# A change to a kernel

A Trainium2 kernel in Tile for eight cores. Each change is traced through the code before it is run; then its result is given, and at the end why.

## The inputs

From the reference program:

~~~python
kernel_name = 'mk_adj_preln_d2_adj_r2_2b9f6e'
~~~

The reference program's inputs, by name, type and shape, before any split over the cores:

~~~text
x: bfloat16 [3327, 256]
adj: bfloat16 [3327, 3327]
L0_gnn_W_sa: bfloat16 [256, 256]
L0_gnn_a_sa: bfloat16 [1, 512]
L0_gnn_W_gcnb: bfloat16 [256, 256]
L0_gnn_b_gcnb: bfloat16 [256]
L0_gnn_Wa: bfloat16 [1, 512]
L0_gnn_ba: bfloat16 [1]
L0_gnn_Wb: bfloat16 [1, 512]
L0_gnn_bb: bfloat16 [1]
L1_gnn_W: bfloat16 [256, 256]
L1_gnn_b: bfloat16 [256]
~~~

## The kernel

This version passes the check below.

~~~python
from contextlib import ExitStack
from concourse import mybir
import concourse.bass as bass
from concourse.libnrt import PhysicalAddress
from concourse.masks import make_identity
from concourse.replica_groups import get_dma_mask_from_physical, logical_to_physical_core_id
BF = mybir.dt.bfloat16
F32 = mybir.dt.float32
U16 = mybir.dt.uint16
ALU = mybir.AluOpType
ACT = mybir.ActivationFunctionType
N = 3327
D = 256
R = 416
HX = 262
CH = [(0, 128), (128, 128), (256, 128), (384, 32)]
H1 = 256
W2 = R - H1
EPS = 1e-5
BIG = 32768.0
def input_shard_spec():
    return {}
def kernel(tc, ins, outs):
    with tc.sbuf_pool(name="sb", bufs=1) as sb, tc.psum_pool(name="ps", bufs=1) as ps, tc.manual_schedule():
        def group(name, w):
            return [sb.tile([128, 8, w], BF, name=f"{name}{c}", tag=f"{name}{c}") for c in range(3)] + [
                sb.tile([128, 2, w], BF, name=f"{name}3", tag=f"{name}3")]
        hg, h2g = group("hg", HX), group("h2g", D)
        og = [sb.tile([n, 8, D], BF, name=f"og{c}", tag=f"og{c}") for c, (o, n) in enumerate(CH)]
        with ExitStack() as stack:
            pid = body(tc, ins, outs, sb, ps, stack, hg, h2g, og)
        out = outs[0]
        sp, act = tc.nc.sync, tc.nc.scalar
        with tc.If(pid == 0):
            for c, (o, n) in enumerate(CH):
                sp.dma_start(out=out[0:7 * R, :].rearrange("(r l) f -> l r f", l=R)[o:o + n], in_=og[c][:, 0:7, :])
                act.dma_start(out=out[2911 + o:2911 + o + n, :], in_=og[c][:, 7, :])
def to_rank0(tc, cc, dsts, srcs, sems, done):
    for arm in tc.SwitchCoreId([mybir.EngineType.Pool], n=512):
        rank = arm.logical % 8
        target = logical_to_physical_core_id(arm.logical - rank, arm.node_id_4)
        pa = PhysicalAddress.from_phys(target, node_id=arm.node_id_4)
        mask = get_dma_mask_from_physical(int(arm) % 128, target)
        for dst, src, sem in zip(dsts, srcs, sems):
            cc.remote_dma(dst[:, rank, :], src, remote_sem=sem, local_sem=done, pid=pa.pnc, routing_id=pa.rid,
                          dma_engine_mask=mask)
        if rank == 0:
            inc = sum(bin(get_dma_mask_from_physical(logical_to_physical_core_id(arm.logical + r, arm.node_id_4),
                                                     target)).count("1") for r in range(8))
            for dst, sem in zip(dsts, sems):
                cc.wait_inc(sem, inc, acquire=[dst[:]])
        cc.wait_inc(done, bin(mask).count("1") * len(srcs), acquire_for_writing=srcs, block_collective=True)
def body(tc, ins, outs, sb, ps, stack, hg, h2g, og):
    nc = tc.nc
    x, adj = ins["x"], ins["adj"]
    pe, dve, act, pool, sp = nc.tensor, nc.vector, nc.scalar, nc.gpsimd, nc.sync
    def S(shape, dt, name, tag=None):
        return sb.tile(shape, dt, name=name, tag=tag or name)
    def P(shape, dt, tag, bufs=1):
        return ps.tile(shape, dt, name=f"p_{tag}", tag=tag, bufs=bufs)
    def TR(shape, dt=F32):
        return P(shape, dt, "tr", 3)
    pid = sp.partition_id()
    base = nc.s_assert_within(sp.snap(pid * R - (pid + 1) // 8), 0, N - R,
                               skip_runtime_bounds_check_because="pid is in range(8)")
    rows = S([12, 128], BF, "rows")
    act.dma_start(out=rows[0:4, :], in_=ins["L0_gnn_a_sa"][0, :].rearrange("(q p) -> q p", p=128))
    wsa = S([128, 2, D], BF, "wsa")
    act.dma_start(out=wsa[:], in_=ins["L0_gnn_W_sa"].rearrange("(k p) o -> p k o", p=128))
    act.dma_start(out=rows[4:8, :], in_=ins["L0_gnn_Wa"][0, :].rearrange("(q p) -> q p", p=128))
    act.dma_start(out=rows[8:12, :], in_=ins["L0_gnn_Wb"][0, :].rearrange("(q p) -> q p", p=128))
    dum = S([1, 1], F32, "dum")
    dve.memset(dum[:], 0.0)
    act.activation(dum[:], dum[:], ACT.Exp)
    xo = S([128, 4, D], BF, "xo")
    sp.dma_start(out=xo[:, 0, :], in_=x[bass.ds(base, 128), :])
    sp.dma_start(out=xo[:, 1:3, :], in_=x[bass.ds(base + 128, 256), :].rearrange("(c p) f -> p c f", p=128))
    sp.dma_start(out=xo[:32, 3, :], in_=x[bass.ds(base + 384, 32), :])
    A = [S([104, 4, 832], BF, f"A{b}") for b in range(4)]
    pool.memset(A[3][:, :, R:R + 1], 0.0)
    def load_adj(b):
        segs = [(0, 832 * b, 832)] if b < 3 else [(0, 2496, 416), (417, 2912, 415)]
        for o, s, n in segs:
            sp.dma_start(out=A[b][:, :, o:o + n],
                         in_=adj[bass.ds(base, R), s:s + n].rearrange("(c p) f -> p c f", p=104))
    load_adj(0)
    load_adj(1)
    wb = S([128, 2, 258], BF, "wb")
    brow = S([128, 258], BF, "brow")
    pool.memset(brow[:], 0.0)
    w1 = S([128, 2, D], BF, "w1")
    b1row = S([128, D], BF, "b1row")
    pool.memset(b1row[:], 0.0)
    def late_loads():
        load_adj(2)
        load_adj(3)
        sp.dma_start(out=wb[:, :, 0:D], in_=ins["L0_gnn_W_gcnb"].rearrange("(k p) o -> p k o", p=128))
        sp.dma_start(out=brow[0:1, 0:D], in_=ins["L0_gnn_b_gcnb"][:].rearrange("(a f) -> a f", a=1))
        sp.dma_start(out=brow[0:1, D:D + 1], in_=ins["L0_gnn_ba"][:].rearrange("(a f) -> a f", a=1))
        sp.dma_start(out=brow[0:1, D + 1:D + 2], in_=ins["L0_gnn_bb"][:].rearrange("(a f) -> a f", a=1))
        sp.dma_start(out=w1[:], in_=ins["L1_gnn_W"].rearrange("(k p) o -> p k o", p=128))
        sp.dma_start(out=b1row[0:1, :], in_=ins["L1_gnn_b"][:].rearrange("(a f) -> a f", a=1))
    zz = S([128, 512], BF, "zz")
    pool.memset(zz[:], 0.0)
    ident = S([128, 128], BF, "ident")
    make_identity(nc, ident[:])
    identf = S([128, 128], F32, "identf")
    make_identity(nc, identf[:])
    ones = S([128, 128], BF, "ones")
    pool.memset(ones[:], 1.0)
    onesf = S([128, 1], F32, "onesf")
    pool.memset(onesf[:], 1.0)
    mhalf = S([128, 4], F32, "mhalf")
    pool.memset(mhalf[:], -0.5)
    one_row = S([128, 128], BF, "one_row")
    pool.memset(one_row[:], 0.0)
    pool.memset(one_row[0:1, :], 1.0)
    hx = S([128, 4, HX], BF, "hx")
    pool.memset(hx[:, :, D:D + 2], 1.0)
    cc = stack.enter_context(
        tc.collective(replica_groups=[list(range(8))], shared_outs=[t[:] for t in hg + h2g + og], sems=13))
    def zero_bank(t):
        pe.matmul(t, zz[:, 0:128], zz[:], start=True, stop=False, skip_group_check=True)
    bank = {}
    for t in ("A1", "A2", "E2"):
        bank[t] = P([128, 512], F32, t)
    def warm(n):
        for _ in range(n):
            pe.matmul(bank["E2"][:], zz[:, 0:128], zz[:], start=False, stop=False, skip_group_check=True)
    zero_bank(bank["E2"][:])
    warm(1)
    rt = TR([128, 12], BF)
    pe.transpose(rt[:], rows[:], ident[:12, :12])
    rc = S([128, 12], BF, "rc")
    dve.tensor_copy(rc[:], rt[:])
    wT = S([128, 2, D], BF, "wT")
    wtp = TR([128, 2, D], BF)
    for oc in range(2):
        for k in range(2):
            pe.transpose(wtp[:, oc, k * 128:(k + 1) * 128], wsa[:, k, oc * 128:(oc + 1) * 128], ident[:])
    dve.tensor_copy(wT[:], wtp[:])
    abc = S([128, 4, 128], BF, "abc")
    act.copy(abc[:], rc[:, 0:4].unsqueeze(2).to_broadcast([128, 4, 128]))
    vps = TR([128, 2, D])
    for s in range(2):
        for oc in range(2):
            pe.matmul(vps[:, s, :], abc[:, 2 * s + oc, :], wT[:, oc, :], start=(oc == 0), stop=(oc == 1))
    for t in ("A1", "A2"):
        zero_bank(bank[t][:])
    warm(4)
    vbc = S([128, 2, D], F32, "vbc")
    act.copy(vbc[:], vps[:])
    xn = S([128, 4, D], F32, "xn")
    scr = S([128, D], F32, "scr")
    st = S([128, 4, 6], F32, "st")
    mv = S([128, 4, 2], F32, "mv")
    dve.memset(mv[:], 1.0)
    rstd = S([128, 4], F32, "rstd")
    nmr = S([128, 4], F32, "nmr")
    sl = S([128, 4], F32, "sl")
    dve.memset(sl[:], 0.0)
    sr = S([128, 4], F32, "sr")
    ve = S([128, 4], F32, "ve")
    def stats(cs):
        bstats(cs)
        astats(cs)
    def bstats(cs):
        for c in cs:
            n = CH[c][1]
            dve.bn_stats(st[:n, c, :], xo[:n, c, :])
    def astats(cs):
        for c in cs:
            n = CH[c][1]
            dve.bn_aggr(mv[:n, c, :], st[:n, c, :])
        lo, hi = cs[0], cs[-1] + 1
        dve.tensor_scalar(ve[:, lo:hi], mv[:, lo:hi, 1], EPS, None, op0=ALU.add)
        pool.tensor_tensor(rstd[:, lo:hi], ve[:, lo:hi], mhalf[:, lo:hi], op=ALU.pow)
    def shift(lo, hi):
        dve.scalar_tensor_tensor(nmr[:, lo:hi], mv[:, lo:hi, 0], -1.0, rstd[:, lo:hi], op0=ALU.mult, op1=ALU.mult)
    def normed(c, eng):
        n = CH[c][1]
        cs = slice(c, c + 1)
        eng.tensor_scalar(xn[:n, c, :], xo[:n, c, :], rstd[:n, cs], nmr[:n, cs], op0=ALU.mult, op1=ALU.add)
    def relu1(c):
        n = CH[c][1]
        cs = slice(c, c + 1)
        act.activation(hx[:n, c, 0:D], xo[:n, c, :], ACT.Relu, bias=nmr[:n, cs], scale=rstd[:n, cs])
    def right_score(c):
        n = CH[c][1]
        cs = slice(c, c + 1)
        dve.scalar_tensor_tensor(scr[:n, :], xn[:n, c, :], 0.0, vbc[:n, 1, :], op0=ALU.max, op1=ALU.mult,
                                 accum_out=sr[:n, cs])
    def right_score_out(c):
        n = CH[c][1]
        cs = slice(c, c + 1)
        dve.tensor_scalar(hx[:n, c, D + 2:D + 4].bitcast(F32), sr[:n, cs], -0.99, None, op0=ALU.mult)
        act.activation(hx[:n, c, D + 4:D + 6].bitcast(F32), sr[:n, cs], ACT.Exp, scale=-0.01)
    def left_score(c):
        n = CH[c][1]
        dve.scalar_tensor_tensor(scr[:n, :], xn[:n, c, :], 0.0, vbc[:n, 0, :], op0=ALU.max, op1=ALU.mult,
                                 accum_out=sl[:n, c:c + 1])
    def bcast(cc, dst, src, c, sem):
        if c < 3:
            inc = cc.remote_dma_broadcast_einops(dst[c][:].bitcast(U16), src[:, c, :].bitcast(U16), remote_sem=sem,
                                                 repeat="R p f -> S p R f")
        else:
            inc = cc.remote_dma_broadcast_einops(dst[3][:].bitcast(U16).rearrange("p t f -> p (t f)"),
                                                 src[:32, 3, :].bitcast(U16),
                                                 remote_sem=sem, repeat="R (t p) f -> S (R p) (t f)",
                                                 sizes=dict(t=2))
        cc.wait_inc(sem, inc, acquire=[dst[c][:]])
    sems = cc.sems
    wg = S([128, 2, 2], BF, "wg")
    def gate_weights():
        dve.tensor_copy(wb[:, :, D], rc[:, 4:6])
        dve.tensor_copy(wb[:, :, D + 1], rc[:, 8:10])
        dve.tensor_copy(wg[:, :, 0], rc[:, 6:8])
        dve.tensor_copy(wg[:, :, 1], rc[:, 10:12])
    prs = {}
    for b in range(4):
        for c in range(3):
            prs[(b, c)] = [(2 * b, c), (2 * b + 1, c)]
    prs[(None, 3)] = [(0, 3), (1, 3)]
    Ar = S([104, 4, 2, 8, 16], BF, "Ar")
    def gather_rem(b):
        src = A[b][:].rearrange("i c (r l) -> i c r l", l=R)
        for t in range(2):
            lo = 384 + 16 * t
            pool.tensor_copy(Ar[:, :, t, 2 * b:2 * b + 2, :], src[:, :, :, lo:lo + 16])
    adjT, mT = {}, {}
    seq = [(b, c) for c in range(3) for b in range(2)] + [(b, c) for b in (2, 3) for c in range(3)] + [(None, 3)]
    tps = {}
    def transp(p):
        key = seq[p]
        b = key[0]
        tp = TR([128, 2, 512], BF)
        for k, (r, c) in enumerate(prs[key]):
            for ci in range(4):
                if c < 3:
                    off = (r % 2) * R + c * 128
                    src = A[b][:, ci, off:off + 128]
                else:
                    src = Ar[:, ci, r, :, :].rearrange("i r l -> i (r l)")
                pe.transpose(tp[:, k, ci * 104:(ci + 1) * 104], src, ident[:104, :104])
        tps[p] = tp
    def evac(p, eng):
        at = S([128, 2, R], BF, f"adjT{p}")
        if eng is act:
            act.copy(at[:], tps[p][:, :, 0:R])
        else:
            dve.tensor_copy(at[:], tps[p][:, :, 0:R])
        adjT[seq[p]] = at
    def mask(p):
        mt = S([128, 2, R], BF, f"mT{p}")
        dve.tensor_scalar(mt[:], adjT[seq[p]][:], 0.0, -BIG, op0=ALU.is_equal, op1=ALU.mult)
        mT[seq[p]] = mt
    cu = S([128, 4], F32, "cu")
    sln = S([128, R], F32, "sln")
    def left_rows():
        slp = P([128, 512], F32, "E10")
        for c, (o, n) in enumerate(CH):
            pe.matmul(slp[:, o:o + n], sl[:n, c:c + 1].to_broadcast([n, 128]), identf[:n, :n], start=True, stop=True)
        act.mul(sln[:], slp[:, 0:R], -0.99)
        act.activation(cu[:], sl[:], ACT.Exp, scale=0.01)
    hT = S([128, 2, R], BF, "hT")
    def own_hT():
        tp = TR([128, 2, 512], BF)
        for d in range(2):
            for c, (o, n) in enumerate(CH):
                pe.transpose(tp[:, d, o:o + n], hx[:n, c, d * 128:(d + 1) * 128], ident[:n, :n])
        act.copy(hT[:], tp[:, :, 0:R])
    after_sends = S([32, 1], F32, "after_sends")
    stats([0])
    stats([1, 2])
    transp(0)
    transp(2)
    shift(0, 1)
    normed(0, dve)
    relu1(0)
    stats([3])
    right_score(0)
    right_score_out(0)
    shift(1, 3)
    bcast(cc, hg, hx, 0, sems[0])
    normed(1, pool)
    relu1(1)
    evac(0, act)
    left_score(0)
    shift(3, 4)
    right_score(1)
    normed(2, pool)
    right_score_out(1)
    relu1(2)
    bcast(cc, hg, hx, 1, sems[1])
    transp(4)
    warm(2)
    left_score(1)
    normed(3, pool)
    right_score(2)
    evac(2, act)
    right_score_out(2)
    relu1(3)
    bcast(cc, hg, hx, 2, sems[2])
    left_score(2)
    right_score(3)
    left_score(3)
    right_score_out(3)
    bcast(cc, hg, hx, 3, sems[3])
    sp.dma_start(out=after_sends[:], in_=hx[0:32, 3, D + 4:D + 6].bitcast(F32))
    late_loads()
    transp(1)
    warm(2)
    evac(1, dve)
    left_rows()
    evac(4, act)
    mask(0)
    transp(3)
    warm(2)
    gather_rem(0)
    mask(1)
    gather_rem(1)
    evac(3, dve)
    hv = [S([128, 8, 258], BF, f"hv{c}") for c in range(3)] + [S([128, 2, 258], BF, "hv3")]
    A1 = bank["A1"][:].rearrange("p (d n) -> p d n", d=2)
    A2 = bank["A2"][:, 0:2 * W2].rearrange("p (d n) -> p d n", d=2)
    E1 = [P([128, 512], F32, f"E1{c}") for c in range(2)]
    E2 = bank["E2"][:, 0:2 * W2].rearrange("p (d n) -> p d n", d=2)
    T2 = bank["A2"][:, 2 * W2:3 * W2]
    e1, e2 = {}, {}
    ws = {}
    NF = 8
    ef = {}
    def scores(s, lo, n):
        key = seq[s]
        w = sb.tile([128, 2, R], F32, name="w", tag="w", bufs=3)[:, :, 0:n]
        for k, (r, c) in enumerate(prs[key]):
            dve.scalar_tensor_tensor(w[:, k, :], sln[:, lo:lo + n], hg[c][:, r, D + 2:D + 4].bitcast(F32),
                                     mT[key][:, k, lo:lo + n], op0=ALU.add, op1=ALU.min)
        ws[(s, lo)] = w
    def scores1(s):
        scores(s, 0, R if s < NF else H1)
    def weights1(s):
        if s < NF:
            if s % 4 == 0:
                ef[s // 4] = S([128, 4, 2, R], BF, f"ef{s // 4}", f"A{s // 4}")
            e = ef[s // 4][:, s % 4, :, :]
            act.activation(e, ws[(s, 0)], ACT.Exp)
            e1[s], e2[s] = e[:, :, 0:H1], e[:, :, H1:R]
        else:
            e = sb.tile([128, 2, H1], BF, name="e1", tag="e1", bufs=4)
            act.activation(e[:], ws[(s, 0)], ACT.Exp)
            e1[s] = e
    def weights2(s):
        e = sb.tile([128, 2, W2], BF, name="e2", tag="e2", bufs=5)
        act.activation(e[:], ws[(s, H1)], ACT.Exp)
        e2[s] = e
    def values(s):
        for r, c in prs[seq[s]]:
            pool.tensor_scalar(hv[c][:, r, :], hg[c][:, r, 0:258], hg[c][:, r, D + 4:D + 6].bitcast(F32), 1.0,
                               op0=ALU.mult, op1=ALU.mult)
    def agg_a(s, dst, lo, n):
        key = seq[s]
        for k, (r, c) in enumerate(prs[key]):
            for d in range(2):
                pe.matmul(dst[:, d, :], hg[c][:, r, d * 128:(d + 1) * 128], adjT[key][:, k, lo:lo + n],
                          start=False, stop=False, skip_group_check=True)
    def agg_e1(s):
        for k, (r, c) in enumerate(prs[seq[s]]):
            for i in range(2):
                pe.matmul(E1[i][:, 0:258], e1[s][:, k, i * 128:(i + 1) * 128], hv[c][:, r, :],
                          start=(s == 0 and k == 0), stop=(s == 12 and k == 1))
    def agg_e2(s):
        for k, (r, c) in enumerate(prs[seq[s]]):
            for d in range(2):
                pe.matmul(E2[:, d, :], hv[c][:, r, d * 128:(d + 1) * 128], e2[s][:, k, :],
                          start=False, stop=False, skip_group_check=True)
    def sum_e2(ss):
        g = 0
        for s in ss:
            for k, (r, c) in enumerate(prs[seq[s]]):
                pe.matmul(T2[32 * g:32 * g + 1, :], hv[c][:, r, D:D + 1], e2[s][:, k, :],
                          start=False, stop=False, skip_group_check=True, tile_position=(0, 32 * g))
                g += 1
    AT = S([128, 2, R], BF, "AT")
    x05 = S([128, 4, D], F32, "x05")
    t1 = S([128, 4, D], F32, "t1")
    g = S([128, 4, 2], F32, "g")
    pool.memset(g[:], 0.5)
    ET = S([128, 2, R], BF, "ET")
    x1 = S([128, 4, D], F32, "x1")
    y = S([128, 4, D], F32, "y")
    h2 = S([128, 4, D], BF, "h2")
    st2 = S([128, 4, 6], F32, "st2")
    mv2 = S([128, 4, 2], F32, "mv2")
    pool.memset(mv2[:], 1.0)
    rs2 = S([128, 4], F32, "rs2")
    ca = S([128, 4], F32, "ca")
    gate_weights()
    def gcn_branch(c):
        o, n = CH[c]
        xb = TR([128, 258])
        for d in range(2):
            pe.matmul(xb[:n, :], AT[:, d, o:o + n], wb[:, d, :], start=(d == 0), stop=False, skip_group_check=True)
        pe.matmul(xb[:n, :], one_row[:, :n], brow[:], start=False, stop=False, skip_group_check=True)
        for d in range(2):
            pe.matmul(xb[:n, D:D + 2], hT[:, d, o:o + n], wg[:, d, :], start=False, stop=(d == 1),
                      skip_group_check=True)
        act.activation(g[:n, c, :], xb[:n, D:D + 2], ACT.Tanh, scale=0.5)
        dve.tensor_scalar(g[:n, c, :], g[:n, c, :], 0.5, 0.5, op0=ALU.mult, op1=ALU.add)
        dve.tensor_scalar(t1[:n, c, :], xb[:n, 0:D], g[:n, c, 1:2], None, op0=ALU.mult)
    def gate(lo, hi, total):
        dve.scalar_tensor_tensor(ca[:, lo:hi], cu[:, lo:hi], EPS, total, op0=ALU.mult, op1=ALU.add)
        dve.reciprocal(ca[:, lo:hi], ca[:, lo:hi])
        dve.tensor_tensor(ca[:, lo:hi], g[:, lo:hi, 0], ca[:, lo:hi], op=ALU.mult)
    def attn_branch(c):
        o, n = CH[c]
        cs = slice(c, c + 1)
        xa = TR([128, D])
        for d in range(2):
            pe.matmul(xa[:n, :], ET[:, d, o:o + n], wsa[:, d, :], start=(d == 0), stop=(d == 1))
        dve.scalar_tensor_tensor(y[:n, c, :], xa[:n, :], ca[:n, cs], t1[:n, c, :], op0=ALU.mult, op1=ALU.add)
        act.activation(y[:n, c, :], y[:n, c, :], ACT.Tanh, scale=0.5)
    def residual(c):
        n = CH[c][1]
        dve.scalar_tensor_tensor(x1[:n, c, :], y[:n, c, :], 0.5, x05[:n, c, :], op0=ALU.mult, op1=ALU.add)
        dve.bn_stats(st2[:n, c, :], x1[:n, c, :])
    def norm2(lo, hi):
        for c in range(lo, hi):
            n = CH[c][1]
            dve.bn_aggr(mv2[:n, c, :], st2[:n, c, :])
        dve.tensor_scalar(ve[:, lo:hi], mv2[:, lo:hi, 1], EPS, None, op0=ALU.add)
        pool.tensor_tensor(rs2[:, lo:hi], ve[:, lo:hi], mhalf[:, lo:hi], op=ALU.pow)
        for c in range(lo, hi):
            n = CH[c][1]
            dve.tensor_scalar(y[:n, c, :], x1[:n, c, :], mv2[:n, c, 0:1], 0.0, op0=ALU.subtract, op1=ALU.max)
    def norm2_apply(lo, hi):
        for c in range(lo, hi):
            n = CH[c][1]
            act.mul(h2[:n, c, :], y[:n, c, :], rs2[:n, c:c + 1])
            bcast(cc, h2g, h2, c, sems[4 + c])
    LAG = 3
    late_t = {3: 6, 4: 7, 5: 8, 6: 9, 7: 10, 8: 11, 9: 12}
    for s in range(13):
        scores1(s)
        if s == 0:
            transp(5)
            evac(5, act)
        if s + 2 < 13:
            mask(s + 2)
        if s in (5, 8):
            gather_rem(2 if s == 5 else 3)
        values(s)
        agg_a(s, A1, 0, H1)
        if s in late_t:
            transp(late_t[s])
        if s == 12:
            act.copy(AT[:, :, 0:H1], A1)
        if s >= 1:
            weights1(s - 1)
        if s in late_t:
            evac(late_t[s], act)
        if s == 2:
            own_hT()
        if s >= LAG:
            agg_e1(s - LAG)
    msum = [S([128, 2, R], BF, f"msum{i}") for i in range(3)]
    def mask_sum(acc, eng, terms):
        first, second = (mT[seq[i]] for i in terms[:2])
        eng.tensor_tensor(msum[acc][:], first[:], second[:], op=ALU.add)
        for i in terms[2:]:
            mask_add(acc, i, eng)
    def mask_add(acc, i, eng=dve):
        eng.tensor_tensor(msum[acc][:], msum[acc][:], mT[seq[i]][:], op=ALU.add)
    mask_sum(1, dve, (5, 6))
    mask_sum(2, dve, (7, 8))
    mask_add(1, 9)
    mask_add(2, 10)
    weights1(12)
    agg_e1(10)
    agg_a(0, A2, H1, W2)
    gcn_branch(0)
    agg_e1(11)
    gcn_branch(1)
    agg_a(1, A2, H1, W2)
    agg_e1(12)
    pool.tensor_scalar(x05[:, 0:2, :], xo[:, 0:2, :], 0.5, 1.0, op0=ALU.add, op1=ALU.mult)
    t2s = S([128, 256], F32, "t2s")
    pool.memset(t2s[:], 1.0)
    pool.tensor_scalar(x05[:, 2:3, :], xo[:, 2:3, :], 0.5, 1.0, op0=ALU.add, op1=ALU.mult)
    pool.tensor_scalar(x05[:32, 3:4, :], xo[:32, 3:4, :], 0.5, 1.0, op0=ALU.add, op1=ALU.mult)
    mask_sum(0, pool, (0, 1, 2, 3, 4))
    esb = S([128, 2, D], BF, "esb")
    act.copy(esb[:, 0, :], E1[0][:, 0:D])
    act.copy(esb[:, 1, :], E1[1][:, 0:D])
    for c in range(2):
        gate(c, c + 1, E1[c][:, D:D + 1])
    for c in range(2):
        for s in range(2 + 3 * c, 5 + c):
            agg_a(s, A2, H1, W2)
        tp = TR([128, 2, 128], BF)
        for d in range(2):
            pe.transpose(tp[:, d, :], esb[:, c, d * 128:(d + 1) * 128], ident[:])
        if c == 0:
            act.copy(ET[:, :, 0:128], tp[:])
        else:
            dve.tensor_copy(ET[:, :, 128:256], tp[:])
    scores(8, H1, W2)
    for s in range(6, 8):
        agg_a(s, A2, H1, W2)
    attn_branch(0)
    attn_branch(1)
    weights2(8)
    for s in range(8, 13):
        agg_a(s, A2, H1, W2)
    act.copy(AT[:, :, H1:R], A2)
    residual(0)
    residual(1)
    norm2(0, 2)
    scores(9, H1, W2)
    scores(10, H1, W2)
    weights2(9)
    for s in range(0, 4):
        agg_e2(s)
    norm2_apply(0, 2)
    weights2(10)
    scores(11, H1, W2)
    scores(12, H1, W2)
    weights2(11)
    weights2(12)
    mask_add(1, 11)
    for s in range(4, 13):
        agg_e2(s)
        if s == 7:
            gcn_branch(2)
            gcn_branch(3)
        if s == 10:
            for q in range(0, 13, 2):
                sum_e2(range(q, min(q + 2, 13)))
    dve.tensor_copy(t2s[:, 0:W2], T2)
    act.copy(ET[:, :, H1:R], E2)
    mask_add(2, 12)
    CT = S([128, 2, R], BF, "CT")
    ob = S([128, 4, D], BF, "ob")
    PART = [(0, 128), (128, 256), (256, R)]
    Cb = [P([128, 512], F32, t) for t in ("A1", "E10", "E11")]
    C = [Cb[i][:, 0:2 * (hi - lo)].rearrange("p (d n) -> p d n", d=2) for i, (lo, hi) in enumerate(PART)]
    seq2 = [(b, c) for c in range(3) for b in range(4)] + [(None, 3)]
    def agg2(parts, lo_s, hi_s):
        for s in range(lo_s, hi_s):
            for k, (r, c) in enumerate(prs[seq2[s]]):
                for d in range(2):
                    for i in parts:
                        lo, hi = PART[i]
                        pe.matmul(C[i][:, d, :], h2g[c][:, r, d * 128:(d + 1) * 128], adjT[seq2[s]][:, k, lo:hi],
                                  start=(s == 0 and k == 0 and d == 0), stop=False, skip_group_check=True)
    def own2(c):
        o, n = CH[c]
        i = min(c, 2)
        for d in range(2):
            pe.matmul(C[i][:, d, o - PART[i][0]:o - PART[i][0] + n], h2[:n, c, d * 128:(d + 1) * 128],
                      dg[:n, o:o + n], start=False, stop=False, skip_group_check=True)
    tcol = TR([128, 2])
    for i in range(2):
        pe.matmul(tcol[:, i:i + 1], t2s[:, i * 128:(i + 1) * 128], onesf[:], start=True, stop=True)
    gate(2, 4, tcol[:])
    agg2([0, 1], 0, 1)
    attn_branch(2)
    attn_branch(3)
    residual(2)
    norm2(2, 3)
    residual(3)
    norm2(3, 4)
    agg2([0, 1], 1, 8)
    norm2_apply(2, 3)
    norm2_apply(3, 4)
    who = nc.partition_id(engines=[mybir.EngineType.SP, mybir.EngineType.Activation])
    deg = S([128, R], F32, "deg")
    dinv = S([128, R], F32, "dinv")
    dg = S([128, R], BF, "dg")
    degp = TR([128, R])
    dve.tensor_tensor(msum[1][:], msum[1][:], msum[2][:], op=ALU.add)
    for m in range(2):
        for k in range(2):
            pe.matmul(degp[:], ones[:], msum[m][:, k, :], start=(m == 0 and k == 0), stop=(m == 1 and k == 1))
    dve.tensor_scalar(deg[:], degp[:], 1.0 / BIG, 26.0 * 128.0, op0=ALU.mult, op1=ALU.add)
    dve.tensor_scalar(deg[:], deg[:], 1.0, None, op0=ALU.max)
    dve.scalar_tensor_tensor(dg[:, 0:384].rearrange("p (c n) -> p c n", c=3),
                             deg[:, 0:384].rearrange("p (c n) -> p c n", c=3), 1.0,
                             ident[:].unsqueeze(1).to_broadcast([128, 3, 128]), op0=ALU.add, op1=ALU.mult)
    dve.scalar_tensor_tensor(dg[:32, 384:R], deg[:32, 384:R], 1.0, ident[:32, :32], op0=ALU.add, op1=ALU.mult)
    dve.reciprocal(dinv[:], deg[:])
    agg2([2], 0, 8)
    def finish(i):
        lo, hi = PART[i]
        dve.tensor_tensor(CT[:, :, lo:hi], C[i], dinv[:, lo:hi].unsqueeze(1).to_broadcast([128, 2, hi - lo]),
                          op=ALU.mult)
    zps = {}
    def bias(c):
        n = CH[c][1]
        zps[c] = TR([128, D])
        pe.matmul(zps[c][:n, :], one_row[:, :n], b1row[:], start=True, stop=False)
    def outputs(c):
        o, n = CH[c]
        zp = zps[c]
        for d in range(2):
            pe.matmul(zp[:n, :], CT[:, d, o:o + n], w1[:, d, :], start=False, stop=(d == 1))
        dve.scalar_tensor_tensor(ob[:n, c, :], zp[:n, :], 0.0, x1[:n, c, :], op0=ALU.max, op1=ALU.add)
    agg2([0], 8, 12)
    own2(0)
    agg2([0], 12, 13)
    finish(0)
    bias(0)
    agg2([1], 8, 11)
    outputs(0)
    own2(1)
    agg2([1], 11, 13)
    finish(1)
    bias(1)
    agg2([2], 8, 10)
    outputs(1)
    bias(2)
    bias(3)
    own2(2)
    own2(3)
    agg2([2], 10, 13)
    finish(2)
    outputs(2)
    outputs(3)
    to_rank0(tc, cc, og, [ob[:n, c, :] for c, (o, n) in enumerate(CH)], sems[8:12], sems[12])
    return who
~~~

## The check

Each version is built for the chip and then run in the instruction-level simulator with its race detector on. The run must end, and the outputs must be finite and agree with the reference within bounds. A version can fail by a data race, a semaphore race, a deadlock, NaN or inf, wrong values, a read of memory that it has not written, or a refusal by the build. The simulator fills memory that was never written with NaN and refuses most reads of bytes that still belong to an earlier tile. Tile gives a tile its slot at its first write; tiles of one tag take their slots in the order in which the code first writes them, while other ready work may be reordered; a deadlock over slots is found when the kernel is built.

## Change 1, to the kernel above

~~~diff
--- before.py
+++ after.py
@@ -63,12 +63,11 @@
     pid = sp.partition_id()
     base = nc.s_assert_within(sp.snap(pid * R - (pid + 1) // 8), 0, N - R,
                                skip_runtime_bounds_check_because="pid is in range(8)")
-    rows = S([12, 128], BF, "rows")
-    act.dma_start(out=rows[0:4, :], in_=ins["L0_gnn_a_sa"][0, :].rearrange("(q p) -> q p", p=128))
+    rows = S([4, 128], BF, "rows")
+    act.dma_start(out=rows[:], in_=ins["L0_gnn_a_sa"][0, :].rearrange("(q p) -> q p", p=128))
     wsa = S([128, 2, D], BF, "wsa")
     act.dma_start(out=wsa[:], in_=ins["L0_gnn_W_sa"].rearrange("(k p) o -> p k o", p=128))
-    act.dma_start(out=rows[4:8, :], in_=ins["L0_gnn_Wa"][0, :].rearrange("(q p) -> q p", p=128))
-    act.dma_start(out=rows[8:12, :], in_=ins["L0_gnn_Wb"][0, :].rearrange("(q p) -> q p", p=128))
+    grows = S([8, 128], BF, "grows")
     dum = S([1, 1], F32, "dum")
     dve.memset(dum[:], 0.0)
     act.activation(dum[:], dum[:], ACT.Exp)
@@ -94,6 +93,8 @@
     def late_loads():
         load_adj(2)
         load_adj(3)
+        sp.dma_start(out=grows[0:4, :], in_=ins["L0_gnn_Wa"][0, :].rearrange("(q p) -> q p", p=128))
+        sp.dma_start(out=grows[4:8, :], in_=ins["L0_gnn_Wb"][0, :].rearrange("(q p) -> q p", p=128))
         sp.dma_start(out=wb[:, :, 0:D], in_=ins["L0_gnn_W_gcnb"].rearrange("(k p) o -> p k o", p=128))
         sp.dma_start(out=brow[0:1, 0:D], in_=ins["L0_gnn_b_gcnb"][:].rearrange("(a f) -> a f", a=1))
         sp.dma_start(out=brow[0:1, D:D + 1], in_=ins["L0_gnn_ba"][:].rearrange("(a f) -> a f", a=1))
@@ -129,76 +130,64 @@
             pe.matmul(bank["E2"][:], zz[:, 0:128], zz[:], start=False, stop=False, skip_group_check=True)
     zero_bank(bank["E2"][:])
     warm(1)
-    rt = TR([128, 12], BF)
-    pe.transpose(rt[:], rows[:], ident[:12, :12])
-    rc = S([128, 12], BF, "rc")
+    rt = TR([128, 4], BF)
+    pe.transpose(rt[:], rows[:], ident[:4, :4])
+    rc = S([128, 4], BF, "rc")
     dve.tensor_copy(rc[:], rt[:])
     wT = S([128, 2, D], BF, "wT")
     wtp = TR([128, 2, D], BF)
     for oc in range(2):
         for k in range(2):
             pe.transpose(wtp[:, oc, k * 128:(k + 1) * 128], wsa[:, k, oc * 128:(oc + 1) * 128], ident[:])
-    dve.tensor_copy(wT[:], wtp[:])
-    abc = S([128, 4, 128], BF, "abc")
-    act.copy(abc[:], rc[:, 0:4].unsqueeze(2).to_broadcast([128, 4, 128]))
     vps = TR([128, 2, D])
-    for s in range(2):
+    for s in (1, 0):
         for oc in range(2):
-            pe.matmul(vps[:, s, :], abc[:, 2 * s + oc, :], wT[:, oc, :], start=(oc == 0), stop=(oc == 1))
+            q = 2 * s + oc
+            pe.matmul(vps[:, s, :], rc[:, q:q + 1].to_broadcast([128, 128]), wT[:, oc, :],
+                      start=(oc == 0), stop=(oc == 1))
     for t in ("A1", "A2"):
         zero_bank(bank[t][:])
     warm(4)
     vbc = S([128, 2, D], F32, "vbc")
-    act.copy(vbc[:], vps[:])
-    xn = S([128, 4, D], F32, "xn")
+    vsum = S([128, 2], F32, "vsum")
     scr = S([128, D], F32, "scr")
     st = S([128, 4, 6], F32, "st")
     mv = S([128, 4, 2], F32, "mv")
     dve.memset(mv[:], 1.0)
     rstd = S([128, 4], F32, "rstd")
     nmr = S([128, 4], F32, "nmr")
-    sl = S([128, 4], F32, "sl")
-    dve.memset(sl[:], 0.0)
-    sr = S([128, 4], F32, "sr")
+    acc = S([128, 2, 4], F32, "acc")
+    dve.memset(acc[:], 0.0)
+    mvs = S([128, 2, 4], F32, "mvs")
+    slq = S([128, 4], F32, "slq")
     ve = S([128, 4], F32, "ve")
-    def stats(cs):
-        bstats(cs)
-        astats(cs)
-    def bstats(cs):
-        for c in cs:
-            n = CH[c][1]
-            dve.bn_stats(st[:n, c, :], xo[:n, c, :])
-    def astats(cs):
-        for c in cs:
+    def bstats(c):
+        n = CH[c][1]
+        dve.bn_stats(st[:n, c, :], xo[:n, c, :])
+    def astats(lo, hi):
+        for c in range(lo, hi):
             n = CH[c][1]
             dve.bn_aggr(mv[:n, c, :], st[:n, c, :])
-        lo, hi = cs[0], cs[-1] + 1
         dve.tensor_scalar(ve[:, lo:hi], mv[:, lo:hi, 1], EPS, None, op0=ALU.add)
         pool.tensor_tensor(rstd[:, lo:hi], ve[:, lo:hi], mhalf[:, lo:hi], op=ALU.pow)
     def shift(lo, hi):
         dve.scalar_tensor_tensor(nmr[:, lo:hi], mv[:, lo:hi, 0], -1.0, rstd[:, lo:hi], op0=ALU.mult, op1=ALU.mult)
-    def normed(c, eng):
-        n = CH[c][1]
-        cs = slice(c, c + 1)
-        eng.tensor_scalar(xn[:n, c, :], xo[:n, c, :], rstd[:n, cs], nmr[:n, cs], op0=ALU.mult, op1=ALU.add)
     def relu1(c):
         n = CH[c][1]
         cs = slice(c, c + 1)
         act.activation(hx[:n, c, 0:D], xo[:n, c, :], ACT.Relu, bias=nmr[:n, cs], scale=rstd[:n, cs])
-    def right_score(c):
+    def dots(s, c):
         n = CH[c][1]
-        cs = slice(c, c + 1)
-        dve.scalar_tensor_tensor(scr[:n, :], xn[:n, c, :], 0.0, vbc[:n, 1, :], op0=ALU.max, op1=ALU.mult,
-                                 accum_out=sr[:n, cs])
-    def right_score_out(c):
-        n = CH[c][1]
-        cs = slice(c, c + 1)
-        dve.tensor_scalar(hx[:n, c, D + 2:D + 4].bitcast(F32), sr[:n, cs], -0.99, None, op0=ALU.mult)
-        act.activation(hx[:n, c, D + 4:D + 6].bitcast(F32), sr[:n, cs], ACT.Exp, scale=-0.01)
-    def left_score(c):
-        n = CH[c][1]
-        dve.scalar_tensor_tensor(scr[:n, :], xn[:n, c, :], 0.0, vbc[:n, 0, :], op0=ALU.max, op1=ALU.mult,
-                                 accum_out=sl[:n, c:c + 1])
+        dve.scalar_tensor_tensor(scr[:n, :], xo[:n, c, :], mv[:n, c, 0:1], vbc[:n, s, :], op0=ALU.max, op1=ALU.mult,
+                                 accum_out=acc[:n, s, c:c + 1])
+    def scaled(s, lo, hi, dst):
+        dve.scalar_tensor_tensor(mvs[:, s, lo:hi], mv[:, lo:hi, 0], vsum[:, s:s + 1], acc[:, s, lo:hi],
+                                 op0=ALU.mult, op1=ALU.subtract)
+        dve.scalar_tensor_tensor(dst, mvs[:, s, lo:hi], 0.99, rstd[:, lo:hi], op0=ALU.mult, op1=ALU.mult)
+    def right_scores(lo, hi):
+        hf = hx[:, lo:hi, D + 2:D + 6].bitcast(F32)
+        scaled(1, lo, hi, hf[:, :, 0])
+        act.activation(hf[:, :, 1], hf[:, :, 0], ACT.Exp, scale=0.01 / 0.99)
     def bcast(cc, dst, src, c, sem):
         if c < 3:
             inc = cc.remote_dma_broadcast_einops(dst[c][:].bitcast(U16), src[:, c, :].bitcast(U16), remote_sem=sem,
@@ -212,10 +201,12 @@
     sems = cc.sems
     wg = S([128, 2, 2], BF, "wg")
     def gate_weights():
-        dve.tensor_copy(wb[:, :, D], rc[:, 4:6])
-        dve.tensor_copy(wb[:, :, D + 1], rc[:, 8:10])
-        dve.tensor_copy(wg[:, :, 0], rc[:, 6:8])
-        dve.tensor_copy(wg[:, :, 1], rc[:, 10:12])
+        rg = TR([128, 8], BF)
+        pe.transpose(rg[:], grows[:], ident[:8, :8])
+        dve.tensor_copy(wb[:, :, D], rg[:, 0:2])
+        dve.tensor_copy(wb[:, :, D + 1], rg[:, 4:6])
+        dve.tensor_copy(wg[:, :, 0], rg[:, 2:4])
+        dve.tensor_copy(wg[:, :, 1], rg[:, 6:8])
     prs = {}
     for b in range(4):
         for c in range(3):
@@ -259,9 +250,9 @@
     def left_rows():
         slp = P([128, 512], F32, "E10")
         for c, (o, n) in enumerate(CH):
-            pe.matmul(slp[:, o:o + n], sl[:n, c:c + 1].to_broadcast([n, 128]), identf[:n, :n], start=True, stop=True)
-        act.mul(sln[:], slp[:, 0:R], -0.99)
-        act.activation(cu[:], sl[:], ACT.Exp, scale=0.01)
+            pe.matmul(slp[:, o:o + n], slq[:n, c:c + 1].to_broadcast([n, 128]), identf[:n, :n], start=True, stop=True)
+        act.copy(sln[:], slp[:, 0:R])
+        act.activation(cu[:], slq[:], ACT.Exp, scale=-0.01 / 0.99)
     hT = S([128, 2, R], BF, "hT")
     def own_hT():
         tp = TR([128, 2, 512], BF)
@@ -270,56 +261,51 @@
                 pe.transpose(tp[:, d, o:o + n], hx[:n, c, d * 128:(d + 1) * 128], ident[:n, :n])
         act.copy(hT[:], tp[:, :, 0:R])
     after_sends = S([32, 1], F32, "after_sends")
-    stats([0])
-    stats([1, 2])
+    bstats(0)
+    dve.tensor_copy(wT[:], wtp[:])
+    astats(0, 1)
+    act.activation(vbc[:, 1, :], vps[:, 1, :], ACT.Identity, accum_out=vsum[:, 1:2])
+    act.activation(vbc[:, 0, :], vps[:, 0, :], ACT.Identity, accum_out=vsum[:, 0:1])
+    for c in range(1, 4):
+        bstats(c)
+    astats(1, 4)
     transp(0)
     transp(2)
     shift(0, 1)
-    normed(0, dve)
     relu1(0)
-    stats([3])
-    right_score(0)
-    right_score_out(0)
-    shift(1, 3)
+    dots(1, 0)
+    right_scores(0, 1)
     bcast(cc, hg, hx, 0, sems[0])
-    normed(1, pool)
+    shift(1, 4)
     relu1(1)
-    evac(0, act)
-    left_score(0)
-    shift(3, 4)
-    right_score(1)
-    normed(2, pool)
-    right_score_out(1)
-    relu1(2)
+    for c in range(1, 4):
+        dots(1, c)
+    right_scores(1, 4)
     bcast(cc, hg, hx, 1, sems[1])
     transp(4)
     warm(2)
-    left_score(1)
-    normed(3, pool)
-    right_score(2)
+    relu1(2)
+    bcast(cc, hg, hx, 2, sems[2])
+    relu1(3)
+    bcast(cc, hg, hx, 3, sems[3])
+    sp.dma_start(out=after_sends[:], in_=hx[0:32, 3, 0:2].bitcast(F32))
+    late_loads()
+    for c in range(4):
+        dots(0, c)
+    scaled(0, 0, 4, slq[:])
+    evac(0, act)
     evac(2, act)
-    right_score_out(2)
-    relu1(3)
-    bcast(cc, hg, hx, 2, sems[2])
-    left_score(2)
-    right_score(3)
-    left_score(3)
-    right_score_out(3)
-    bcast(cc, hg, hx, 3, sems[3])
-    sp.dma_start(out=after_sends[:], in_=hx[0:32, 3, D + 4:D + 6].bitcast(F32))
-    late_loads()
     transp(1)
+    left_rows()
+    transp(3)
     warm(2)
     evac(1, dve)
-    left_rows()
+    mask(0)
     evac(4, act)
-    mask(0)
-    transp(3)
-    warm(2)
+    mask(1)
     gather_rem(0)
-    mask(1)
+    evac(3, dve)
     gather_rem(1)
-    evac(3, dve)
     hv = [S([128, 8, 258], BF, f"hv{c}") for c in range(3)] + [S([128, 2, 258], BF, "hv3")]
     A1 = bank["A1"][:].rearrange("p (d n) -> p d n", d=2)
     A2 = bank["A2"][:, 0:2 * W2].rearrange("p (d n) -> p d n", d=2)
@@ -395,7 +381,6 @@
     pool.memset(mv2[:], 1.0)
     rs2 = S([128, 4], F32, "rs2")
     ca = S([128, 4], F32, "ca")
-    gate_weights()
     def gcn_branch(c):
         o, n = CH[c]
         xb = TR([128, 258])
@@ -439,16 +424,18 @@
             act.mul(h2[:n, c, :], y[:n, c, :], rs2[:n, c:c + 1])
             bcast(cc, h2g, h2, c, sems[4 + c])
     LAG = 3
-    late_t = {3: 6, 4: 7, 5: 8, 6: 9, 7: 10, 8: 11, 9: 12}
+    late_t = {4: 6, 5: 7, 6: 8, 7: 9, 8: 10, 9: 11, 10: 12}
     for s in range(13):
         scores1(s)
         if s == 0:
             transp(5)
             evac(5, act)
-        if s + 2 < 13:
+        if s < 4:
             mask(s + 2)
-        if s in (5, 8):
-            gather_rem(2 if s == 5 else 3)
+        elif 4 < s < 12:
+            mask(s + 1)
+        if s in (6, 8):
+            gather_rem(2 if s == 6 else 3)
         values(s)
         agg_a(s, A1, 0, H1)
         if s in late_t:
@@ -463,6 +450,7 @@
             own_hT()
         if s >= LAG:
             agg_e1(s - LAG)
+    gate_weights()
     msum = [S([128, 2, R], BF, f"msum{i}") for i in range(3)]
     def mask_sum(acc, eng, terms):
         first, second = (mT[seq[i]] for i in terms[:2])
@@ -541,8 +529,8 @@
     mask_add(2, 12)
     CT = S([128, 2, R], BF, "CT")
     ob = S([128, 4, D], BF, "ob")
-    PART = [(0, 128), (128, 256), (256, R)]
-    Cb = [P([128, 512], F32, t) for t in ("A1", "E10", "E11")]
+    PART = [(0, 128), (128, 256), (256, 384), (384, R)]
+    Cb = [P([128, 512], F32, t) for t in ("A1", "E10", "E11", "A2")]
     C = [Cb[i][:, 0:2 * (hi - lo)].rearrange("p (d n) -> p d n", d=2) for i, (lo, hi) in enumerate(PART)]
     seq2 = [(b, c) for c in range(3) for b in range(4)] + [(None, 3)]
     def agg2(parts, lo_s, hi_s):
@@ -555,7 +543,7 @@
                                   start=(s == 0 and k == 0 and d == 0), stop=False, skip_group_check=True)
     def own2(c):
         o, n = CH[c]
-        i = min(c, 2)
+        i = c
         for d in range(2):
             pe.matmul(C[i][:, d, o - PART[i][0]:o - PART[i][0] + n], h2[:n, c, d * 128:(d + 1) * 128],
                       dg[:n, o:o + n], start=False, stop=False, skip_group_check=True)
@@ -616,14 +604,16 @@
     agg2([1], 11, 13)
     finish(1)
     bias(1)
-    agg2([2], 8, 10)
+    agg2([2], 8, 11)
     outputs(1)
     bias(2)
+    own2(2)
+    agg2([2], 11, 13)
+    finish(2)
     bias(3)
-    own2(2)
+    agg2([3], 0, 13)
     own2(3)
-    agg2([2], 10, 13)
-    finish(2)
+    finish(3)
     outputs(2)
     outputs(3)
     to_rank0(tc, cc, og, [ob[:n, c, :] for c, (o, n) in enumerate(CH)], sems[8:12], sems[12])
~~~

### Trace

1. Hunks in order.
- `rows` shrinks to [4,128]. A new `grows` [8,128] is loaded on the SP queue inside `late_loads`.
- `rt` and `rc` shrink to 4 columns. `abc` goes, and the `vps` stationary operand becomes `rc[:, q:q + 1].to_broadcast([128, 128])`. The line `dve.tensor_copy(wT[:], wtp[:])` leaves its place. `act.copy(vbc...)` also leaves.
- `xn`, `sl` and `sr` go. `vsum`, `acc`, `mvs` and `slq` arrive, with `dots`, `scaled` and `right_scores`.
- `gate_weights` takes a "tr" PSUM slot and a transpose. `left_rows` reads `slq`.
- The start sequence is rewritten. The `wT` copy reappears there, after `bstats(0)`, and `vbc` is written there by two ACTIVATEs with `accum_out`.
- `gate_weights()` moves behind the 13-trip loop. `late_t`, the `mask` calls and `gather_rem` shift.
- `PART` becomes four parts, the fourth in the tag "A2" bank.

2. Row loads. `pe.transpose(rt[:], rows[:], ident[:4, :4])` reads four rows, all written by the one ACT-queue DMA. `rc` is [128,4], and the columns used are q = 2s+oc: 2 and 3 for s=1, 0 and 1 for s=0. The shapes agree.

3. Who writes `wT` before the `vps` matmuls? In the new text the order is: `wT = S([128, 2, D], BF, "wT")`, `wtp = TR(...)`, four transposes into `wtp`, then `vps = TR([128, 2, D])`, then `pe.matmul(vps[:, s, :], rc[:, q:q + 1].to_broadcast([128, 128]), wT[:, oc, :], ...)`. These matmuls are plain statements of `body`, not inside a deferred function. First trip: s=1, oc=0, q=2, reading `wT[:, 0, :]`. Last trip: s=0, oc=1, q=1, reading `wT[:, 1, :]`. Nothing printed above them writes `wT`.

4. Where is the write now? It is `dve.tensor_copy(wT[:], wtp[:])`, after `bstats(0)` in the start sequence, behind all the function definitions. Dependencies are recorded as instructions are traced, so the matmul is the earlier access and the copy the later one. The pair becomes a write after a read: the copy waits for the four matmuls, and never the reverse. Could another tile of tag "wT" have supplied the data? The tag defaults to the name, and the name "wT" occurs once, so there is no earlier holder. Could reordering repair it? A reversal of this write after a read is not permitted. The four matmuls therefore read 128 x 512 bf16 values that nothing has written. This finding is certain on every schedule.

5. Consequence. With NaN fill, `rc * NaN` makes all of `vps` NaN. `vbc` and `vsum` follow, then `acc`, the scores and the exponentials. The read of unwritten memory stands before all of that. It could also be met already at build, since a tile gets its slot at its first write and this one is read without one. The deciding event is the same read.

6. Score algebra, for completeness. `dots` forms sum of max(x, m)·v, and `scaled` forms (m·vsum − acc)·0.99·rstd. Since relu((x−m)·rstd) = rstd·(max(x,m) − m), this is −0.99·score. `right_scores` then takes exp(0.01/0.99 · −0.99·sr) = exp(−0.01·sr), as before. `cu` uses −0.01/0.99 on `slq`, which gives exp(0.01·sl). The values would match.

7. Partial chunk 3. `scaled(..., 0, 4, ...)` covers all 128 partitions while `dots(·, 3)` writes 32. `dve.memset(acc[:], 0.0)` and `dve.memset(mv[:], 1.0)` cover the other 96, and `rstd` there is (1+EPS)^−0.5. Those bytes are written.

8. `hf = hx[:, lo:hi, D + 2:D + 6].bitcast(F32)`: 258 bf16 elements are 516 bytes and the row of 262 is 524 bytes, both multiples of 4. The fp32 start is aligned, as the Trainium skill's SBUF operand rule asks. `hf[:, :, 0]` is columns 258–259 and `hf[:, :, 1]` 260–261, the columns `scores` and `values` read.

9. Broadcast of hx chunks. `bcast(..., 1, ...)` follows `relu1(1)` and `right_scores(1, 4)`, which fills the score columns of chunks 1 to 3. Chunks 2 and 3 are sent after `relu1(2)` and `relu1(3)`. Each send reads its own chunk only, so the later `relu1` writes are disjoint from it.

10. "tr" slots, three of them. `rt`, `wtp`, `vps` take them; `transp(0)` takes rt's after the `rc` copy, `transp(2)` wtp's after the late `wT` copy, `transp(4)` vps's after the two ACTIVATEs. `transp(1)` needs transp(0)'s slot, and `evac(0, act)` stands before it; `transp(3)` follows `evac(2, act)`; `transp(5)` follows `evac(4, act)`. The chain has no cycle: the `wT` copy waits only for the transposes and the four matmuls, which wait for `rc`.

11. Masks. For s = 0..3, masks 2..5; s = 4 none; s = 5..11, masks 6..12. `scores1(6)` at s=6 finds mask 6 from s=5, whose `adjT` came by `evac(6)` at s=4. Mask 12 at s=11 follows `evac(12)` at s=10. `gather_rem(3)` at s=8 precedes `transp(12)` at s=10, and `gather_rem(2)` at s=6 also does.

12. `gate_weights` after the loop: `grows` is loaded by both SP DMAs in `late_loads`, and the `wb` and `wg` writes precede `gcn_branch(0)`, which is called later.

13. Fourth part. `Cb[3]` is a new "A2" tile of one bank. Its first write is `agg2([3], 0, 13)`, long after `act.copy(AT[:, :, H1:R], A2)` and `dve.tensor_copy(t2s[:, 0:W2], T2)`, the last readers of the old one. `C[3]` is columns 0:64, its first matmul has `start` at s=0, k=0, d=0, and `own2(3)` lands at offset 0 with n=32. `outputs(3)` comes after `finish(3)`.

14. Ranking. Only step 4 holds a fault, and it is certain: the `vps` matmuls read `wT` ahead of its single write. NaN in outputs would be its later effect. The forecast is that this version fails at the first `vps` matmul with a read of memory never written.

Verdict before the run: it reads memory that it has not written, or goes out of bounds (chance of passing: 4 in 100).

### Result

The version read memory that it had not written, or went out of bounds.

~~~text
concourse.bass_interp.WorkerFailure: Worker process crashed during simulation: 1 (exit code 1), 2 (exit code 1), 3 (exit code 1), 4 (exit code 1), 5 (exit code 1), 6 (exit code 1), 7 (exit code 1), 8 (exit code 1)
Worker 1 raised RuntimeError: Attempt to read data for sbuf tensor wT_176 (id: 40) accessed memory that's uninitialized
(The other workers' errors are in this exception's `raised`, and on stderr.)
~~~

## Trying a fix

Steps 3 and 4 already found this. The message's `wT_176` is the tile `wT`, read by the `vps` matmuls ahead of its only copy; all eight workers stop there. The repair must put the writer first. Moving the matmuls behind the copy keeps `bstats(0)` ahead of it on VectorE.

~~~diff
--- before.py
+++ after.py
@@ -141,9 +141,4 @@
             pe.transpose(wtp[:, oc, k * 128:(k + 1) * 128], wsa[:, k, oc * 128:(oc + 1) * 128], ident[:])
     vps = TR([128, 2, D])
-    for s in (1, 0):
-        for oc in range(2):
-            q = 2 * s + oc
-            pe.matmul(vps[:, s, :], rc[:, q:q + 1].to_broadcast([128, 128]), wT[:, oc, :],
-                      start=(oc == 0), stop=(oc == 1))
     for t in ("A1", "A2"):
         zero_bank(bank[t][:])
@@ -264,4 +259,9 @@
     bstats(0)
     dve.tensor_copy(wT[:], wtp[:])
+    for s in (1, 0):
+        for oc in range(2):
+            q = 2 * s + oc
+            pe.matmul(vps[:, s, :], rc[:, q:q + 1].to_broadcast([128, 128]), wT[:, oc, :],
+                      start=(oc == 0), stop=(oc == 1))
     astats(0, 1)
     act.activation(vbc[:, 1, :], vps[:, 1, :], ACT.Identity, accum_out=vsum[:, 1:2])
~~~

The copy now fills `wT` before the four matmuls read it, and they still precede both ACTIVATEs. `vps` keeps its place as third "tr" tile, before `transp(0)`, so the slot chain has no cycle. The A1, A2 and E2 matmuls now run earlier, in other banks. The remaining risk is code that the first stop hid: `accum_out` on `vsum`, the strided `hf` view, and the fourth part in bank A2. None shows a fault on reading. Chance of passing: 85 in 100.

The patched version passed the check.

The run confirms that `wT` is filled before the `vps` matmuls read it; the patched version was not run on a chip. The patch cures the fault and keeps `bstats(0)` ahead of the copy. It gives up only the place of these matmuls ahead of `zero_bank` and `warm(4)`. "all eight workers stop there" goes too far: eight crashed, but only worker 1's error is printed.

## Why change 1 failed

Tile records dependencies in program order, so a read traced before the tile's only write never waits for that write. The check's own rule, that a read of unwritten memory fails, then decides the case. In the first kernel the copy stood directly before `abc`, ahead of the loop.

A chip would be harmed too. The matmuls would multiply whatever bytes `wT` held, and `vbc`, `vsum` and the scores would follow from them.

The trace in hindsight. The forecast before the first run was right, and by the true cause. Steps 3 and 4 decided it, and their finding holds. Only step 4's phrase "behind all the function definitions" goes too far, since `scores` and the functions after it are defined later.

Step 5 left open whether the build or the simulator would object; the message says "during simulation", so the build let it through.

Step 10's claim that the slot chain has no cycle is borne out by the build, since a deadlock over slots is found there. The masks of step 11 and the fourth part of step 13 lie behind the point where the failing run stopped. The patched version keeps the lines of those two steps unchanged, and it passed.

To carry over. When a change moves a write of a tile later, find every read that needs the data of that write and check that each still follows it in program order, because Tile takes its dependencies from that order and does not make a read wait for a write traced after it.
